# A change to a kernel

A Trainium2 kernel in Tile. Each change is traced through the code before it is run; then its result is given, and at the end why.

## The inputs

The reference program's inputs, by name, type and shape:

~~~text
L0_attn_hidden_states: float32 [2, 1024, 1024]
L0_attn_Wqkv: float32 [3072, 1024]
L0_attn_q_ln_w: float32 [1024]
L0_attn_q_ln_b: float32 [1024]
L0_attn_k_ln_w: float32 [1024]
L0_attn_k_ln_b: float32 [1024]
L0_attn_Wout: float32 [1024, 1024]
L0_ffn_weight_real: float32 [1024, 1024]
L0_ffn_bias: float32 [1024]
~~~

## The kernel

This version passes the check below.

~~~python
from contextlib import ExitStack
import concourse.bass as bass
import concourse.tile as tile
from concourse import mybir
from concourse.masks import make_identity
from concourse._compat import with_exitstack
FP = mybir.dt.float32
FR = mybir.dt.float32r
BF = mybir.dt.bfloat16
AF = mybir.ActivationFunctionType
ALU = mybir.AluOpType
AX = mybir.AxisListType
N_HEADS = 32
HEAD_DIM = 32
CLIP_QKV = 8.0
ALIBI_BIAS_MAX = 8.0
EPS = 1e-5
MASKED = -3.0e38
LOWEST = -3.4e38
@with_exitstack
def parallel_block_kernel(
    ctx: ExitStack,
    tc: tile.TileContext,
    x: bass.AP,
    wqkv_t: bass.AP,
    q_w: bass.AP,
    q_b: bass.AP,
    k_w: bass.AP,
    k_b: bass.AP,
    wout_t: bass.AP,
    wffn_t: bass.AP,
    bias: bass.AP,
    out: bass.AP,
):
    nc = tc.nc
    B, S, D = x.shape
    P = 128
    NT = S // P
    NC = D // P
    HALF = 512
    NH2 = D // HALF
    G = 4
    NQB = S // HALF
    NQ = HALF // P
    LAG = 9
    RING = 28
    AHEAD, BEHIND = 70, 24
    ONE, SHORT, TURN = 0.915, 1.03, 0.55
    BEFORE = 0.4
    PART, FOLD, SWITCH = 0.95 / 512, 0.3 / 512, 0.1
    QK_SCALE = HEAD_DIM ** (-0.5)
    slopes = [2.0 ** (-(h + 1) * ALIBI_BIAS_MAX / N_HEADS) for h in range(N_HEADS)]
    ctx.enter_context(tc.manual_schedule())
    const = ctx.enter_context(tc.tile_pool(name="const", bufs=1))
    pair_pool = ctx.enter_context(tc.tile_pool(name="pair", bufs=2))
    wpool = ctx.enter_context(tc.tile_pool(name="w", bufs=RING))
    group = ctx.enter_context(tc.tile_pool(name="group", bufs=3))
    work = ctx.enter_context(tc.tile_pool(name="work", bufs=2))
    small = ctx.enter_context(tc.tile_pool(name="small", bufs=4))
    dram = ctx.enter_context(tc.tile_pool(name="dram", bufs=2, space=bass.MemoryType.DRAM))
    ps_s = ctx.enter_context(tc.tile_pool(name="ps_s", bufs=7, space=bass.MemoryType.PSUM))
    ps_o = ctx.enter_context(tc.tile_pool(name="ps_o", bufs=1, space=bass.MemoryType.PSUM))
    nc.scalar.preload_act_table_set("natural_log_exp_and_others")
    ident = const.tile([P, P], FP, tag="ident", name="ident")
    make_identity(nc, ident)
    ident_b = const.tile([P, P], BF, tag="ident_b", name="ident_b")
    nc.vector.tensor_copy(ident_b, ident)
    ones_b = const.tile([P, P], BF, tag="ones_b", name="ones_b")
    nc.vector.memset(ones_b, 1.0)
    ones = const.tile([P, HEAD_DIM], FP, tag="ones", name="ones")
    nc.vector.memset(ones, 1.0)
    mean_w = const.tile([P, P], FP, tag="mean_w", name="mean_w")
    nc.vector.memset(mean_w, 1.0 / D)
    eps_t = const.tile([P, 1], FP, tag="eps", name="eps_t")
    nc.vector.memset(eps_t, EPS)
    NO = NT
    rel = const.tile([P, S], FP, tag="rel", name="rel")
    behind = const.tile([P, P], FP, tag="behind", name="behind")
    pos = const.tile([P, G, NQ], FP, tag="pos", name="pos")
    off = const.tile([P, NO], FP, tag="off", name="off")
    kpos = const.tile([P, N_HEADS, NO], FP, tag="kpos", name="kpos")
    inv_q = const.tile([P, NC], FP, tag="inv_q", name="inv_q")
    lnp = const.tile([P, 4, NC], FP, tag="lnp", name="lnp")
    lnq = const.tile([P, 2, NC], FP, tag="lnq", name="lnq")
    shift_b = const.tile([P, NQ, P], BF, tag="shift", name="shift_b")
    def constants():
        for j, src in enumerate((q_w, q_b, k_w, k_b)):
            nc.sync.dma_start(lnp[:, j, :], src)
        yield 0.0
        nc.gpsimd.iota(
            rel,
            pattern=[[1, S]],
            base=-(S - P),
            channel_multiplier=-1,
            allow_small_or_imprecise_dtypes=True,
        )
        nc.gpsimd.affine_select(
            out=rel,
            in_=rel,
            compare_op=ALU.is_ge,
            fill=MASKED,
            base=S - P,
            pattern=[[-1, S]],
            channel_multiplier=1,
        )
        nc.gpsimd.memset(behind, 0.0)
        nc.gpsimd.affine_select(
            out=behind,
            in_=behind,
            compare_op=ALU.is_ge,
            fill=MASKED,
            base=0,
            pattern=[[1, P]],
            channel_multiplier=-1,
        )
        nc.gpsimd.iota(
            pos,
            pattern=[[0, G], [P, NQ]],
            base=-(HALF // 2),
            channel_multiplier=1,
            allow_small_or_imprecise_dtypes=True,
        )
        nc.gpsimd.iota(
            off,
            pattern=[[P, NO]],
            base=-(NT - NT // NQB) * P - HALF // 2,
            channel_multiplier=1,
            allow_small_or_imprecise_dtypes=True,
        )
        for h in range(N_HEADS):
            if h % 2 == 0:
                yield 0.0
            nc.gpsimd.tensor_scalar(kpos[:, h, :], off, slopes[h], None, ALU.mult)
            r0 = HEAD_DIM * (h % G)
            nc.vector.memset(
                inv_q[r0 : r0 + HEAD_DIM, h // G : h // G + 1], QK_SCALE / slopes[h]
            )
        for j in range(2):
            nc.vector.tensor_tensor(lnq[:, j, :], lnp[:, j, :], inv_q, ALU.mult)
        nc.gpsimd.memset(shift_b, 0.0)
    W = {}
    NI = NC // 2
    ORDER = ("11", "21", "t2", "t3", "t4", "t1", "22")
    kept = {}
    todo = []
    room = [0]
    def half(n):
        return slice(n * HALF, (n + 1) * HALF)
    def plan_load(what, block, c, src):
        def do():
            w = wpool.tile([P, HALF], FP, tag="w", name=f"w_{what}_{block}_{c}")
            nc.sync.dma_start(w, src() if callable(src) else src)
            W[what, block, c] = w
        todo.append((1, do))
    def plan_sum(what, to, a, b, c):
        def do():
            more = W[what, b, c]
            if to == "t3":
                w = W.pop((what, b, c))
            else:
                w = wpool.tile([P, HALF], FP, tag="w", name=f"w_{what}_{to}_{c}")
            eng = nc.vector if what == "k0" else nc.gpsimd
            eng.tensor_tensor(w, W[what, a, c], more, ALU.add)
            W[what, to, c] = w
        cost = int((to, c) != ("t4", 0)) if what == "k0" else 1
        if to == "t3":
            cost = int((what, c) == ("k0", 0))
        todo.append((cost, do))
    def plan_store(what, to, c):
        def do():
            name = f"{what[0]}{to}{c}"
            d = dram.tile([P, HALF], FP, tag=f"w{name}", name=f"wd_{name}", bufs=1)
            nc.gpsimd.dma_start(d, W[what, to, c])
            kept[name] = d
        todo.append((0, do))
    def block_of(src, e0, block):
        r = (int(block[0]) - 1) * HALF
        return src[r : r + HALF, e0 : e0 + D][:, half(int(block[1]) - 1)]
    def plan_again(what, src, e0):
        for block in ORDER:
            for c in range(NI):
                if block[0] == "t":
                    at = lambda name=f"{what[0]}{block}{c}": kept[name]
                else:
                    at = block_of(src, e0, block)[c * P : (c + 1) * P, :]
                plan_load(what, block, c, at)
    later = []
    def plan_first(what, src, e0):
        def put(block, c):
            plan_load(what, block, c, block_of(src, e0, block)[c * P : (c + 1) * P, :])
        start = what == "k0"
        for block in ("11", "21"):
            for c in range(NI):
                put(block, c)
                for _ in range(min(2, len(later))):
                    plan_store(*later.pop(0))
        if start:
            for c in range(NI):
                for block in ("12", "22"):
                    put(block, c)
        for c in range(NI + 2):
            if c < NI and not start:
                for block in ("12", "22"):
                    put(block, c)
            if 0 < c <= NI:
                plan_sum(what, "t1", "11", "12", c - 1)
                plan_sum(what, "t2", "22", "t1", c - 1)
                if not start:
                    plan_sum(what, "t3", "22", "12", c - 1)
            if c > 1:
                for to in ("t1", "t2", "t3"):
                    later.append((what, to, c - 2))
            while later and not start:
                plan_store(*later.pop(0))
        if start:
            for c in range(NI):
                plan_sum(what, "t3", "22", "12", c)
        for c in range(NI + 1):
            if c < NI:
                plan_sum(what, "t4", "21", "t2", c)
            if c > 0:
                later.append((what, "t4", c - 1))
            while later and not start:
                plan_store(*later.pop(0))
    for b in range(B):
        for what, e0 in (("k", D), ("q", 0), ("v", 2 * D)):
            (plan_first if b == 0 else plan_again)(f"{what}{b}", wqkv_t, e0)
    sg = {}
    def plan_signs(n, c):
        def do():
            w = wpool.tile([P, HALF], FP, tag="w", name=f"w_f_{n}_{c}")
            nc.sync.dma_start(w, wffn_t[c * P : (c + 1) * P, half(n)])
            W["f", n, c] = w
            sg[n, c] = wpool.tile([P, HALF], FR, tag="w", name=f"sg_{n}_{c}")
        todo.append((2, do))
    for n in range(NH2):
        for c in range(NC):
            plan_signs(n, c)
    plan_again("o", wout_t, 0)
    def load_weights(count):
        room[0] += count
        while todo and todo[0][0] <= room[0]:
            cost, do = todo.pop(0)
            room[0] -= cost
            do()
    done = set()
    sides = []
    def advance_sides():
        time = 0.0
        for s in list(sides):
            cost = next(s, None)
            if cost is None:
                sides.remove(s)
            else:
                time += cost
        return time
    def io_tile(name):
        return work.tile([P, D], FP, tag="io", name=name, bufs=5)
    def raw_tile(name):
        return work.tile([P, D], FP, tag="raw", name=name, bufs=4)
    def half_tile(name):
        return work.tile([P, HALF], FP, tag="half", name=name, bufs=2)
    def score_bank(name):
        return ps_s.tile([P, HALF], FP, tag="s", name=name)
    def fill_tile(name):
        return score_bank(name)
    def tokens(t):
        return slice(t * P, (t + 1) * P)
    kd, qd, vd, od, xd = ({} for _ in range(5))
    for b in range(B):
        for what, d in (("k", kd), ("q", qd), ("o", od)):
            d[b] = dram.tile([NC, P, S], FP, tag=f"{what}d", name=f"{what}d_{b}")
        for p in range(NT // 2):
            xd[b, p] = dram.tile([P, 8, NI, P], FP, tag=f"xd{p}", name=f"xd_{b}_{p}")
        vd[b] = dram.tile([S, D], FP, tag="vd", name=f"vd_{b}")
    A11, A12, A22, S3, S1, S2, S4 = range(7)
    A21 = S3
    FACTOR = {"11": A11, "21": A12, "t2": S2, "t3": S3, "t4": A22, "t1": S1, "22": S4}
    def pair_tile(name):
        return pair_pool.tile([P, 7, NI, P], FP, tag="pair", name=name)
    def add_up(pr, eng, c0, c1):
        def at(k):
            return pr[:, k, c0:c1, :]
        eng.tensor_tensor(at(S1), at(A21), at(A22), ALU.subtract)
        eng.tensor_tensor(at(S2), at(S1), at(A11), ALU.subtract)
        eng.tensor_tensor(at(S4), at(A12), at(S2), ALU.add)
        eng.tensor_tensor(at(S3), at(A11), at(A21), ALU.subtract)
    def seven(pr, name, what, last, take, blocks=ORDER):
        for block in blocks:
            ps = fill_tile(f"mm_{name}_{block}")
            for c in range(NI):
                nc.tensor.matmul(
                    ps,
                    pr[:, FACTOR[block], c, :],
                    W[what, block, c],
                    start=(c == 0),
                    stop=(c == NI - 1),
                )
                if last:
                    load_weights(1)
                if c < NI - 1:
                    yield ONE
            take(block, ps)
            yield ONE
    def combine(name, ra, rb, ready):
        h = {}
        def plus(dst, ps, other):
            nc.vector.tensor_tensor(dst, ps, other, ALU.add)
        def less(dst, ps, other):
            nc.vector.tensor_tensor(dst, ps, other, ALU.subtract)
        def take(block, ps):
            if block == "11":
                h["u"] = half_tile(f"u_{name}")
                nc.scalar.copy(h["u"], ps)
            elif block == "21":
                plus(ra[:, half(0)], ps, h["u"])
            elif block == "t2":
                plus(h["u"], ps, h["u"])
            elif block == "t3":
                h["u3"] = half_tile(f"u3_{name}")
                plus(h["u3"], ps, h["u"])
            elif block == "t4":
                plus(rb[:, half(0)], ps, h["u3"])
            elif block == "t1":
                less(rb[:, half(1)], ps, h.pop("u3"))
                less(h["u"], ps, h["u"])
                ready(1, rb)
            else:
                plus(ra[:, half(1)], ps, h.pop("u"))
                ready(0, ra)
        return take
    def stats_of(src, what):
        stats = small.tile([P, NH2, 6], FP, tag="stats", name=f"stats_{what}")
        for n in range(NH2):
            nc.vector.bn_stats(stats[:, n, :], src[:, half(n)])
        return stats
    def spread(src, stats, what):
        mv = small.tile([P, 2], FP, tag="mv", name=f"mv_{what}")
        nc.vector.bn_aggr(mv, stats.rearrange("p n s -> p (n s)"))
        rstd = small.tile([P, 1], FP, tag="rstd", name=f"rstd_{what}")
        nc.scalar.activation(rstd, mv[:, 1:2], AF.Ln, bias=eps_t)
        nc.scalar.activation(rstd, rstd, AF.Exp, scale=-0.5)
        yield 0.0
        mean, var = mv[:, 0:1], mv[:, 1:2]
        t = small.tile([P, 1], FP, tag="newton", name=f"newton_{what}")
        nc.vector.tensor_scalar(var, var, EPS, -0.5, ALU.add, ALU.mult)
        nc.vector.scalar_tensor_tensor(t, rstd, var, rstd, ALU.mult, ALU.mult)
        nc.vector.scalar_tensor_tensor(rstd, t, 1.5, rstd, ALU.add, ALU.mult)
        nc.vector.scalar_tensor_tensor(t, mean, -1.0, rstd, ALU.mult, ALU.mult)
        yield 0.0
        nc.scalar.activation(src, src, AF.Identity, bias=t, scale=rstd)
    def transposed(src, c0, what):
        ps = ps_s.tile([P, 4, P], FP, tag="s", name=f"tr_{what}_{c0}")
        for j in range(4):
            nc.tensor.transpose(
                ps[:, j, :], src[:, (c0 + j) * P : (c0 + j + 1) * P], ident
            )
        return ps
    pairs = {}
    xin = {}
    def load_x(b, t):
        xin[b, t] = io_tile(f"x_{b}_{t}")
        nc.sync.dma_start(xin[b, t], x[b, tokens(t), :])
    xn = {}
    def normalize_x(b, t):
        what = f"x{b}_{t}"
        xn[b, t] = xin.pop((b, t))
        yield from spread(xn[b, t], stats_of(xn[b, t], what), what)
    def turn_x(b, t):
        p = t // 2
        if t % 2 == 0:
            pairs[b, p] = pair_tile(f"xT_{b}_{p}")
        pr, d = pairs[b, p], xd[b, p]
        src = xn.pop((b, t))
        for c0, k in ((0, (A11, A21)[t % 2]), (NI, (A12, A22)[t % 2])):
            ps = transposed(src, c0, f"x{b}_{t}")
            nc.scalar.copy(pr[:, k, :, :], ps)
            yield TURN
        if t + 2 < NT:
            load_x(b, t + 2)
        if t % 2 == 0:
            nc.gpsimd.dma_start(d[:, 1:3], pr[:, A11 : A12 + 1])
        else:
            nc.gpsimd.dma_start(d[:, 0], pr[:, A21])
            add_up(pr, nc.vector if (b, p) == (0, 0) else nc.gpsimd, 0, NI)
            done.add(("x", b, p))
            yield 0.0
            nc.gpsimd.dma_start(d[:, 3:], pr[:, A22:])
    def layernorm(b, t):
        yield from normalize_x(b, t)
        for _ in range(3):
            yield 0.0
        yield from turn_x(b, t)
    def load_pair(b, p):
        pairs[b, p] = pair_tile(f"xp_{b}_{p}")
        nc.sync.dma_start(pairs[b, p], xd[b, p][:, 1:])
    def clip(rows):
        nc.vector.tensor_scalar(rows, rows, -CLIP_QKV, CLIP_QKV, ALU.max, ALU.min)
    def to_channels(what, b, t, raw, par, at, d):
        name = f"{what}{b}_{t}"
        yield from spread(raw, stats_of(raw, name), name)
        for _ in range(3):
            yield 0.0
        dst = work.tile([P, NC, P], FP, tag="io", name=f"{what}T_{b}_{t}", bufs=5)
        for c0 in range(0, NC, 4):
            tr = transposed(raw, c0, name)
            for c in range(c0, c0 + 4):
                sc, bi = par[:, at, c : c + 1], par[:, at + 1, c : c + 1]
                nc.scalar.activation(
                    dst[:, c, :], tr[:, c - c0, :], AF.Identity, bias=bi, scale=sc
                )
            yield TURN
        nc.gpsimd.dma_start(d[b][:, :, tokens(t)].rearrange("c p s -> p c s"), dst)
        if t == NT - 2:
            done.add((what, b))
    def projected(what, b, ready):
        if what == "k":
            if b == 0:
                load_x(b, 0)
                load_weights(NI)
                load_x(b, 1)
                load_weights(3 * NI)
                yield from normalize_x(b, 0)
            yield from turn_x(b, 0)
            if b == 0:
                yield from normalize_x(b, 1)
                load_weights(2 * NI)
        for p in range(NT // 2):
            more = p + 1 < NT // 2
            if what == "k" and more:
                if p > 0:
                    sides.append(layernorm(b, 2 * p + 2))
            elif what != "k" and more:
                load_pair(b, p + 1)
            elif what in "kq":
                load_pair(b, 0)
            name = f"{what}{b}_{p}"
            rows = [raw_tile(f"{what}raw_{b}_{2 * p + i}") for i in range(2)]
            def clipped(i, src, p=p):
                clip(src)
                ready(2 * p + i, src)
            take = combine(name, *rows, clipped)
            pr = pairs[b, p]
            args = pr, name, f"{what}{b}", not more, take
            yield from seven(*args, ORDER[:1])
            if what == "k" and p == 0:
                yield from turn_x(b, 1)
                if b == 0:
                    load_weights(NI)
                sides.append(layernorm(b, 2))
            yield from seven(*args, ORDER[1:2])
            if what == "k" and more:
                sides.append(layernorm(b, 2 * p + 3))
            assert ("x", b, p) in done
            yield from seven(*args, ORDER[2:])
    def keys_or_queries(what, b):
        par, at, d = (lnp, 2, kd) if what == "k" else (lnq, 0, qd)
        if (what, b) == ("q", 1):
            sides.append(output_weights())
        def ready(t, rows):
            sides.append(to_channels(what, b, t, rows, par, at, d))
        return projected(what, b, ready)
    def values(b):
        if b > 0:
            sides.append(residual())
        def ready(t, rows):
            nc.gpsimd.dma_start(vd[b][tokens(t), :], rows)
            if t == NT - 3 and b + 1 < B:
                for i in range(2):
                    load_x(b + 1, i)
                    sides.append(normalize_x(b + 1, i))
            if t == NT - 2:
                done.add(("v", b))
        return projected("v", b, ready)
    every_tile = [(b, t) for b in range(B) for t in range(NT)]
    def residual():
        for b, t in every_tile:
            nc.sync.dma_start(out[b, tokens(t), :], x[b, tokens(t), :])
            for _ in range(4):
                yield 0.0
    def output_weights():
        parts = {
            "t1": ("11", "12"),
            "t2": ("22", "11", "12"),
            "t3": ("12", "22"),
            "t4": ("21", "22", "11", "12"),
        }
        full = {}
        for n in range(4):
            for to, of in parts.items():
                if n >= len(of):
                    continue
                src = block_of(wout_t, 0, of[n])
                if n == 0:
                    full[to] = dram.tile([HALF, HALF], FP, tag=f"wo{to}", name=f"wd_o{to}", bufs=1)
                    nc.gpsimd.dma_start(full[to], src)
                else:
                    nc.gpsimd.dma_start(full[to], src, accum_op=ALU.add)
                for _ in range(5):
                    yield 0.0
        for to, w in full.items():
            for c in range(NI):
                kept[f"o{to}{c}"] = w[c * P : (c + 1) * P, :]
    def binary_linear():
        order = [(n, c) for n in range(NH2) for c in range(NC)]
        size = {}
        ab = pair_tile("alpha_bias").rearrange("p k c q -> p (k c q)")
        alpha, bias_bc = ab[:, :D], ab[:, D : 2 * D]
        nc.sync.dma_start(bias_bc, bias.partition_broadcast(P))
        def magnitude(a):
            w = W.pop(("f", *order[a]))
            size[a] = raw_tile(f"absw_{a}")[:, :HALF]
            nc.scalar.activation(size[a], w, AF.Abs)
            nc.scalar.activation(sg[order[a]], w, AF.Sign)
            load_weights(1)
        for a in range(3):
            magnitude(a)
        for a, (n, c) in enumerate(order):
            if c == 0:
                ps = fill_tile(f"ps_a_{n}")
            nc.tensor.matmul(
                ps, mean_w, size.pop(a), start=(c == 0), stop=(c == NC - 1)
            )
            if a + 3 < len(order):
                magnitude(a + 3)
            if c == NC - 1:
                nc.vector.tensor_copy(alpha[:, half(n)], ps)
            yield ONE
        every = every_tile
        ready = {}
        def prepare(b, t):
            xt = work.tile([P, NC, P], FP, tag="io", name=f"xt_{b}_{t}", bufs=5)
            d = xd[b, t // 2]
            if t % 2 == 0:
                nc.sync.dma_start(xt.rearrange("p (k c) q -> p k c q", k=2), d[:, 1:3])
            else:
                nc.sync.dma_start(xt[:, :NI], d[:, 0])
                nc.sync.dma_start(xt[:, NI:], d[:, 3])
            yield 0.0
            hl = []
            for c0 in range(0, NC, NI):
                two = raw_tile(f"hl_{b}_{t}_{c0}").rearrange(
                    "p (h c q) -> p h c q", h=2, c=NI
                )
                hl.append(two)
                nc.scalar.copy(two[:, 0].bitcast(FR), xt[:, c0 : c0 + NI, :])
            yield 0.0
            for two, c0 in zip(hl, range(0, NC, NI)):
                nc.vector.tensor_tensor(
                    two[:, 1].bitcast(FR), xt[:, c0 : c0 + NI, :], two[:, 0], ALU.subtract
                )
            ready[b, t] = hl
            nc.gpsimd.dma_start(out[b, tokens(t), :], bias_bc, accum_op=ALU.add)
        for _ in prepare(*every[0]):
            pass
        for a, (b, t) in enumerate(every):
            hl = ready.pop((b, t))
            last = a + 1 == len(every)
            if last:
                prefetch()
            else:
                sides.append(prepare(*every[a + 1]))
            for n in range(NH2):
                ps = fill_tile(f"mm_f{b}_{t}_{n}")
                for m in range(2 * NC):
                    c = m // 2
                    nc.tensor.matmul(
                        ps,
                        hl[c // NI][:, m % 2, c % NI, :].bitcast(FR),
                        sg[n, c],
                        start=(m == 0),
                        stop=(m == 2 * NC - 1),
                    )
                    if last and m % 2 == 1:
                        load_weights(1)
                    if m % 4 == 3 and m < 2 * NC - 1:
                        yield SHORT
                fo = half_tile(f"fo_{b}_{t}_{n}")
                nc.vector.tensor_tensor(fo, ps, alpha[:, half(n)], ALU.mult)
                nc.gpsimd.dma_start(out[b, tokens(t), half(n)], fo, accum_op=ALU.add)
                yield SHORT
    blocks = [(b, qb, g) for b in range(B) for qb in range(NQB) for g in range(NC)]
    outputs = [
        (b, qb, p) for b in range(B) for qb in range(NQB) for p in range(NQ // 2)
    ]
    next_out = [0]
    loaded = {}
    def prefetch():
        if next_out[0] == len(outputs):
            return
        b, qb, p = outputs[next_out[0]]
        final = (b, qb) == blocks[-1][:2]
        parts = NI - final
        if ("o", b, qb, NI + parts - 1) not in done:
            return
        next_out[0] += 1
        t = qb * NQ + 2 * p
        pr = pair_tile(f"ot_{b}_{t}")
        for k, c0, n, u in (
            (A11, 0, NI, t),
            (A21, 0, NI, t + 1),
            (A12, NI, parts, t),
            (A22, NI, parts, t + 1),
        ):
            nc.sync.dma_start(
                pr[:, k, :n, :], od[b][c0 : c0 + n, :, tokens(u)].rearrange("c p s -> p c s")
            )
        def sums():
            yield 0.0
            yield 0.0
            add_up(pr, nc.gpsimd, 0, parts)
        sides.append(sums())
        loaded[b, qb, p] = pr, sides[-1]
    def output():
        for e in outputs:
            b, qb, p = e
            t = qb * NQ + 2 * p
            while e not in loaded or ("o", b, qb, NC - 1) not in done:
                prefetch()
                if ("o", b, qb, NC - 1) not in done:
                    yield None
            pr, sums = loaded.pop(e)
            for _ in sums:
                pass
            if (b, qb) == blocks[-1][:2]:
                ot = st["ot", b, qb, NC - 1]
                for k, i in ((A12, 0), (A22, 1)):
                    nc.vector.tensor_copy(pr[:, k, NI - 1, :], ot[:, tokens(2 * p + i)])
                add_up(pr, nc.vector, NI - 1, NI)
            def ready(i, rows, b=b, t=t):
                nc.gpsimd.dma_start(out[b, tokens(t + i), :], rows, accum_op=ALU.add)
            rows = [raw_tile(f"or_{b}_{t + i}") for i in range(2)]
            take = combine(f"o{b}_{t}", *rows, ready)
            mine = next_out[0]
            for cost in seven(pr, f"o{b}_{t}", "o", False, take):
                if next_out[0] == mine:
                    prefetch()
                yield cost
    def pieces():
        for b in range(B):
            yield from keys_or_queries("k", b)
            yield from keys_or_queries("q", b)
            yield from values(b)
        yield from binary_linear()
        yield from output()
    left = {"pieces": pieces(), "time": 0.0, "odd": False}
    def fill(time):
        left["time"] += time
        while left["time"] > 0.0:
            cost = next(left["pieces"], None)
            if cost is None:
                left["time"] = 0.0
                break
            left["odd"] = not left["odd"]
            left["time"] -= cost + (0.0 if left["odd"] else advance_sides())
    def fill_until(what):
        while what not in done:
            left["time"] = 0.0
            fill(0.01)
    st = {}
    def load_keys(b, qb, g):
        q = group.tile([P, HALF], FP, tag="q", name=f"qg_{b}_{qb}_{g}", bufs=5)
        nc.sync.dma_start(q, qd[b][g][:, half(qb)])
        k = []
        for n in range(qb + 1):
            k.append(group.tile([P, HALF], FP, tag="k", name=f"kg_{b}_{qb}_{g}_{n}", bufs=6))
            nc.sync.dma_start(k[n], kd[b][g][:, half(n)])
        st["q", b, qb, g], st["k", b, qb, g] = q, k
    def load_values(b, qb, g):
        v = []
        for n in range(qb + 1):
            v.append(
                group.tile([P, NQ, P], FP, tag="v", name=f"vg_{b}_{qb}_{g}_{n}", bufs=4)
            )
            nc.sync.dma_start(
                v[n],
                vd[b][half(n), g * P : (g + 1) * P].rearrange("(t p) d -> p t d", p=P),
            )
        st["v", b, qb, g] = v
    def open_block(*block):
        st[("mx",) + block] = small.tile(
            [P, G, NQ], FP, tag="mx", name="mx_{}_{}_{}".format(*block), bufs=3
        )
    def first_units(qb):
        units = []
        for i in range(qb * NQ, (qb + 1) * NQ):
            for k0 in range(0, (i + 1) * P, HALF):
                units.append([(i, k0, min(HALF, (i + 1) * P - k0))])
        return paired(units, lambda r: r[2])
    def second_units(qb):
        return paired(
            [[(kt, max(kt * P - qb * HALF, 0))] for kt in range((qb + 1) * NQ)],
            lambda r: HALF - r[1],
        )
    def paired(units, size):
        full = [u for u in units if size(u[0]) == HALF]
        rest = sorted((u for u in units if size(u[0]) < HALF), key=lambda u: -size(u[0]))
        out = []
        while rest:
            u = rest.pop(0)
            for w in rest:
                if size(u[0]) + size(w[0]) == HALF:
                    rest.remove(w)
                    u = u + w
                    break
            out.append(u)
        return full + out
    def first_scores(b, qb, g, unit):
        q = st["q", b, qb, g]
        name = "s1_{}_{}_{}_{}".format(b, g, *unit[0][:2])
        banks = [score_bank(f"{name}_{j}") for j in range(G)]
        c0 = 0
        for i, k0, n in unit:
            k = st["k", b, qb, g][k0 // HALF]
            for j in range(G):
                r = slice(32 * j, 32 * j + 32)
                nc.tensor.matmul(
                    banks[j][:, c0 : c0 + n],
                    q[r, tokens(i - qb * NQ)],
                    k[r, :n],
                    start=True,
                    stop=True,
                )
            c0 += n
        for j in range(G):
            c0 = 0
            for i, k0, n in unit:
                at = i - qb * NQ
                o0 = S - (i + 1) * P + k0
                m = st["mx", b, qb, g][:, j, at : at + 1]
                sums = work.tile(
                    [P, HALF], FP, tag="sums", name=f"sums{name}_{j}_{c0}", bufs=1
                )
                nc.vector.tensor_tensor_reduce(
                    out=sums[:, :n],
                    in0=banks[j][:, c0 : c0 + n],
                    in1=rel[:, o0 : o0 + n],
                    scale=1.0,
                    scalar=LOWEST if k0 == 0 else m,
                    op0=ALU.add,
                    op1=ALU.max,
                    accum_out=m,
                )
                c0 += n
    def shifts(b, qb, g):
        mx = st.pop(("mx", b, qb, g))
        sh = small.tile([P, G, NQ], FP, tag="sh", name=f"sh_{b}_{qb}_{g}", bufs=2)
        nc.gpsimd.tensor_tensor(sh, mx, pos, ALU.add)
        nc.gpsimd.tensor_scalar(sh, sh, -1.0, None, ALU.mult)
        sb = shift_b.rearrange("p i (j r) -> p j i r", j=G)
        for n in range(3):
            nc.gpsimd.tensor_copy(sb[:, :, :, n], sh)
            if n < 2:
                nc.gpsimd.tensor_tensor(sh, sh, sb[:, :, :, n], ALU.subtract)
        yield True
        ps = ps_s.tile([P, NQ, P], BF, tag="s", name=f"trs_{b}_{qb}_{g}")
        for i in range(NQ):
            nc.tensor.transpose(ps[:, i, :], shift_b[:, i, :], ident_b)
        rows = small.tile([P, HALF], BF, tag="rows", name=f"rows_{b}_{qb}_{g}", bufs=4)
        nc.scalar.copy(rows, ps.rearrange("p i q -> p (i q)"))
        st["rows", b, qb, g] = rows
    def second_scores(b, qb, g, unit):
        q, rows = st["q", b, qb, g], st["rows", b, qb, g]
        name = f"{b}_{g}_{qb}_{unit[0][0]}"
        banks = [score_bank(f"s2_{name}_{j}") for j in range(G)]
        c0 = 0
        for kt, q0 in unit:
            k = st["k", b, qb, g][kt // NQ]
            c1 = c0 + HALF - q0
            for j in range(G):
                r = slice(32 * j, 32 * j + 32)
                nc.tensor.matmul(
                    banks[j][:, c0:c1],
                    k[r, tokens(kt % NQ)],
                    q[r, q0:],
                    start=(c0 == 0),
                    stop=False,
                )
            c0 = c1
        c0 = 0
        for kt, q0 in unit:
            c1 = c0 + HALF - q0
            for j in range(G):
                r = slice(32 * j, 32 * j + 3)
                nc.tensor.matmul(
                    banks[j][:, c0:c1],
                    ones_b[r, :],
                    rows[r, q0:],
                    start=False,
                    stop=(c1 == HALF or (kt, q0) == unit[-1]),
                )
            c0 = c1
        for j in range(G):
            c0 = 0
            for kt, q0 in unit:
                if kt >= qb * NQ:
                    at = banks[j][:, c0 : c0 + P]
                    nc.vector.tensor_tensor(at, at, behind, ALU.add)
                c0 += HALF - q0
        for j in range(G):
            h = g * G + j
            pT = work.tile([P, HALF], FP, tag="pT", name=f"pT_{name}_{j}", bufs=16)
            c0 = 0
            for kt, q0 in unit:
                c1 = c0 + HALF - q0
                a = kt - qb * NQ + NT - NQ
                nc.scalar.activation(
                    pT[:, c0:c1],
                    banks[j][:, c0:c1],
                    AF.Exp,
                    bias=kpos[:, h, a : a + 1],
                    scale=slopes[h],
                )
                c0 = c1
            st["pT", name, j] = pT
            if unit[0][0] == 0:
                st["sum", b, qb, g, j] = pT
                continue
            c0 = 0
            for kt, q0 in unit:
                c1 = c0 + HALF - q0
                part_sum = st["sum", b, qb, g, j][:, q0:]
                late = (b, qb, g) == blocks[-1] and kt > NT // 2
                eng = nc.vector if late else nc.gpsimd
                eng.tensor_tensor(part_sum, part_sum, pT[:, c0:c1], ALU.add)
                c0 = c1
    def weigh_values(b, qb, g, unit, last):
        name = f"{b}_{g}_{qb}_{unit[0][0]}"
        opening = unit[0][0] == 0
        if opening:
            st["o"] = ps_o.tile([P, HALF], FP, tag="o", name=f"o_{b}_{g}_{qb}")
        po = st["o"]
        c0 = 0
        for kt, q0 in unit:
            v = st["v", b, qb, g][kt // NQ]
            c1 = c0 + HALF - q0
            for j in range(G):
                nc.tensor.matmul(
                    po[32 * j : 32 * j + 32, q0:],
                    v[:, kt % NQ, 32 * j : 32 * j + 32],
                    st["pT", name, j][:, c0:c1],
                    start=opening,
                    stop=last and (kt, q0) == unit[-1],
                )
            c0 = c1
        for j in range(G):
            del st["pT", name, j]
        if last:
            ot = work.tile([P, HALF], FP, tag="ot", name=f"o_{b}_{g}_{qb}")
            nc.scalar.copy(ot, st.pop("o"))
            st["ot", b, qb, g] = ot
    def divide(b, qb, g):
        ps = score_bank(f"den_{b}_{g}_{qb}")
        for j in range(G):
            nc.tensor.matmul(
                ps[32 * j : 32 * j + 32, :],
                ones,
                st.pop(("sum", b, qb, g, j)),
                start=True,
                stop=True,
            )
        inv = work.tile([P, HALF], FP, tag="inv", name=f"inv_{b}_{g}_{qb}", bufs=1)
        nc.scalar.activation(inv, ps, AF.Ln)
        nc.scalar.activation(inv, inv, AF.Exp, scale=-1.0)
        ot = st["ot", b, qb, g]
        if (b, qb, g) == blocks[-1]:
            nc.vector.tensor_tensor(ot, ot, inv, ALU.mult)
        else:
            nc.gpsimd.tensor_tensor(ot, ot, inv, ALU.mult)
            nc.gpsimd.dma_start(od[b][g][:, half(qb)], ot)
        done.add(("o", b, qb, g))
    first, second, opens, closes, weighs, ends = [], [], {}, {}, {}, {}
    for b, qb, g in blocks:
        opens[len(first)] = b, qb, g
        weighs[len(second) + LAG] = b, qb, g
        first += [(b, qb, g, unit) for unit in first_units(qb)]
        second += [(b, qb, g, unit) for unit in second_units(qb)]
        ends[len(second) - 1] = b, qb, g
        closes[len(first)] = b, qb, g
    steps = len(first) + LAG + 1
    def time_of(n):
        time = 0.0
        if n < len(first):
            time += sum(r[2] for r in first[n][3]) * PART + SWITCH
        for m, part_ in ((n - LAG, PART + FOLD), (n - LAG - 1, PART)):
            if 0 <= m < len(second):
                time += sum(HALF - r[1] for r in second[m][3]) * part_ + SWITCH
        return time
    middle = len(first) // B + LAG
    proj = NT // 2 * len(ORDER) * NI * ONE
    shares = []
    for n0, n1, fills in (
        (0, middle, 3 * proj + AHEAD * ONE + 6 * NT * TURN),
        (middle, steps, 1.5 * proj + 2 * NC * ONE + B * NT * 8 * SHORT - BEHIND * ONE),
    ):
        shares.append((fills + sum(time_of(n) for n in range(n0, n1))) / (n1 - n0))
    sides.append(constants())
    fill_until(("q", 0))
    load_keys(*blocks[0])
    fill(proj - AHEAD * ONE)
    chains = []
    for n in range(steps + 1):
        if n + 3 in opens:
            block = opens[n + 3]
            fill_until(("q", block[0]))
            load_keys(*block)
        if n + 2 in weighs:
            block = weighs[n + 2]
            fill_until(("v", block[0]))
            load_values(*block)
        if n in opens:
            open_block(*opens[n])
        if n < len(first):
            first_scores(*first[n])
        closing = shifts(*closes[n]) if n in closes else None
        if closing:
            next(closing)
        m = n - LAG
        if m - 2 in ends:
            divide(*ends[m - 2])
        free = max(shares[n >= middle] - time_of(n), 0.0)
        fill(free * BEFORE)
        if 0 <= m - 1 < len(second):
            weigh_values(*second[m - 1], m - 1 in ends)
        if 0 <= m < len(second):
            second_scores(*second[m])
        for c in chains:
            next(c, None)
        chains = [closing] if closing else []
        fill(free * (1.0 - BEFORE))
    fill(float("inf"))
_OUT = ((2, 1024, 1024), "float32")
def kernel(**inputs):
    import numpy as _np
    import concourse.bacc as _bacc
    import concourse.tile as _tile
    from concourse import mybir as _mybir
    from concourse.bass_utils import run_bass_kernel_spmd as _run
    def given(name):
        return _np.asarray(inputs[name])
    def columns(name):
        return _np.ascontiguousarray(given(name).reshape(-1, 128).T)
    def transposed(name):
        return _np.ascontiguousarray(given(name).T)
    laid = {
        "x": _np.ascontiguousarray(given("L0_attn_hidden_states")),
        "wqkv_t": transposed("L0_attn_Wqkv"),
        "q_w": columns("L0_attn_q_ln_w"),
        "q_b": columns("L0_attn_q_ln_b"),
        "k_w": columns("L0_attn_k_ln_w"),
        "k_b": columns("L0_attn_k_ln_b"),
        "wout_t": transposed("L0_attn_Wout"),
        "wffn_t": transposed("L0_ffn_weight_real"),
        "bias": _np.ascontiguousarray(given("L0_ffn_bias")),
    }
    nc = _bacc.Bacc("TRN2", target_bir_lowering=False, num_devices=1)
    arrays, args = {}, []
    for name, a in laid.items():
        arrays[f"in_{name}_dram"] = a
        args.append(
            nc.dram_tensor(
                f"in_{name}_dram", a.shape, _mybir.dt.from_np(a.dtype), kind="ExternalInput"
            ).ap()
        )
    shape, dtype = _OUT
    args.append(
        nc.dram_tensor(
            "out_dram", shape, _mybir.dt.from_np(_np.dtype(dtype)), kind="ExternalOutput"
        ).ap()
    )
    with _tile.TileContext(nc) as tc:
        parallel_block_kernel(tc, *args)
    r = _run(nc, [arrays], core_ids=[0])
    return r.results[0]["out_dram"]
~~~

## The check

Each version is built for the chip and then run in the instruction-level simulator with its race detector on. The run must end, and the outputs must be finite and agree with the reference within bounds. A version can fail by a data race, a semaphore race, a deadlock, NaN or inf, wrong values, a read of memory that it has not written, or a refusal by the build. The simulator fills memory that was never written with NaN and refuses most reads of bytes that still belong to an earlier tile. Tile gives a tile its slot at its first write; tiles of one tag take their slots in the order in which the code first writes them, while other ready work may be reordered; a deadlock over slots is found when the kernel is built.

## Change 1, to the kernel above

~~~diff
--- before.py
+++ after.py
@@ -681,16 +681,18 @@
         st[("mx",) + block] = small.tile(
             [P, G, NQ], FP, tag="mx", name="mx_{}_{}_{}".format(*block), bufs=3
         )
-    def first_units(qb):
+    def first_units(block):
+        qb = block[1]
         units = []
         for i in range(qb * NQ, (qb + 1) * NQ):
             for k0 in range(0, (i + 1) * P, HALF):
-                units.append([(i, k0, min(HALF, (i + 1) * P - k0))])
-        return paired(units, lambda r: r[2])
-    def second_units(qb):
+                units.append([(block, i, k0, min(HALF, (i + 1) * P - k0))])
+        return paired(units, lambda r: r[3])
+    def second_units(block):
+        qb = block[1]
         return paired(
-            [[(kt, max(kt * P - qb * HALF, 0))] for kt in range((qb + 1) * NQ)],
-            lambda r: HALF - r[1],
+            [[(block, kt, max(kt * P - qb * HALF, 0))] for kt in range((qb + 1) * NQ)],
+            lambda r: HALF - r[2],
         )
     def paired(units, size):
         full = [u for u in units if size(u[0]) == HALF]
@@ -705,18 +707,23 @@
                     break
             out.append(u)
         return full + out
-    def first_scores(b, qb, g, unit):
-        q = st["q", b, qb, g]
-        name = "s1_{}_{}_{}_{}".format(b, g, *unit[0][:2])
+    def in_order(units_of):
+        out = []
+        for a, b in zip(blocks[0::2], blocks[1::2]):
+            left, right = units_of(a), units_of(b)
+            out += left[:-1] + [left[-1] + right[-1]] + right[:-1]
+        return out
+    def first_scores(unit):
+        name = "s1_{}_{}_{}_{}_{}".format(*unit[0][0], *unit[0][1:3])
         banks = [score_bank(f"{name}_{j}") for j in range(G)]
         c0 = 0
-        for i, k0, n in unit:
-            k = st["k", b, qb, g][k0 // HALF]
+        for block, i, k0, n in unit:
+            q, k = st[("q",) + block], st[("k",) + block][k0 // HALF]
             for j in range(G):
                 r = slice(32 * j, 32 * j + 32)
                 nc.tensor.matmul(
                     banks[j][:, c0 : c0 + n],
-                    q[r, tokens(i - qb * NQ)],
+                    q[r, tokens(i - block[1] * NQ)],
                     k[r, :n],
                     start=True,
                     stop=True,
@@ -724,19 +731,21 @@
             c0 += n
         for j in range(G):
             c0 = 0
-            for i, k0, n in unit:
-                at = i - qb * NQ
+            for block, i, k0, n in unit:
+                at = i - block[1] * NQ
                 o0 = S - (i + 1) * P + k0
-                m = st["mx", b, qb, g][:, j, at : at + 1]
+                m = st[("mx",) + block][:, j, at : at + 1]
                 sums = work.tile(
                     [P, HALF], FP, tag="sums", name=f"sums{name}_{j}_{c0}", bufs=1
                 )
+                opened = ("max", block, j, i) in st
+                st["max", block, j, i] = True
                 nc.vector.tensor_tensor_reduce(
                     out=sums[:, :n],
                     in0=banks[j][:, c0 : c0 + n],
                     in1=rel[:, o0 : o0 + n],
                     scale=1.0,
-                    scalar=LOWEST if k0 == 0 else m,
+                    scalar=m if opened else LOWEST,
                     op0=ALU.add,
                     op1=ALU.max,
                     accum_out=m,
@@ -759,13 +768,12 @@
         rows = small.tile([P, HALF], BF, tag="rows", name=f"rows_{b}_{qb}_{g}", bufs=4)
         nc.scalar.copy(rows, ps.rearrange("p i q -> p (i q)"))
         st["rows", b, qb, g] = rows
-    def second_scores(b, qb, g, unit):
-        q, rows = st["q", b, qb, g], st["rows", b, qb, g]
-        name = f"{b}_{g}_{qb}_{unit[0][0]}"
+    def second_scores(unit):
+        name = "{}_{}_{}_{}".format(*unit[0][0], unit[0][1])
         banks = [score_bank(f"s2_{name}_{j}") for j in range(G)]
         c0 = 0
-        for kt, q0 in unit:
-            k = st["k", b, qb, g][kt // NQ]
+        for block, kt, q0 in unit:
+            q, k = st[("q",) + block], st[("k",) + block][kt // NQ]
             c1 = c0 + HALF - q0
             for j in range(G):
                 r = slice(32 * j, 32 * j + 32)
@@ -778,7 +786,8 @@
                 )
             c0 = c1
         c0 = 0
-        for kt, q0 in unit:
+        for block, kt, q0 in unit:
+            rows = st[("rows",) + block]
             c1 = c0 + HALF - q0
             for j in range(G):
                 r = slice(32 * j, 32 * j + 3)
@@ -787,23 +796,24 @@
                     ones_b[r, :],
                     rows[r, q0:],
                     start=False,
-                    stop=(c1 == HALF or (kt, q0) == unit[-1]),
+                    stop=(c1 == HALF or (block, kt, q0) == unit[-1]),
                 )
             c0 = c1
         for j in range(G):
             c0 = 0
-            for kt, q0 in unit:
-                if kt >= qb * NQ:
+            for block, kt, q0 in unit:
+                if kt >= block[1] * NQ:
                     at = banks[j][:, c0 : c0 + P]
                     nc.vector.tensor_tensor(at, at, behind, ALU.add)
                 c0 += HALF - q0
+        parts = []
         for j in range(G):
-            h = g * G + j
             pT = work.tile([P, HALF], FP, tag="pT", name=f"pT_{name}_{j}", bufs=16)
             c0 = 0
-            for kt, q0 in unit:
+            for n, (block, kt, q0) in enumerate(unit):
+                h = block[2] * G + j
                 c1 = c0 + HALF - q0
-                a = kt - qb * NQ + NT - NQ
+                a = kt - block[1] * NQ + NT - NQ
                 nc.scalar.activation(
                     pT[:, c0:c1],
                     banks[j][:, c0:c1],
@@ -811,51 +821,49 @@
                     bias=kpos[:, h, a : a + 1],
                     scale=slopes[h],
                 )
+                if j == 0:
+                    parts.append((block, kt, q0, []))
+                parts[n][3].append(pT[:, c0:c1])
                 c0 = c1
-            st["pT", name, j] = pT
-            if unit[0][0] == 0:
-                st["sum", b, qb, g, j] = pT
+        mine = [p for p in parts if p[0] == parts[0][0]] + st.pop("waiting", [])
+        st["waiting"] = [p for p in parts if p[0] != parts[0][0]]
+        st["parts", unit[0]] = mine
+        for block, kt, q0, pT in mine:
+            if kt == 0:
+                st[("sum",) + block] = pT
                 continue
-            c0 = 0
-            for kt, q0 in unit:
-                c1 = c0 + HALF - q0
-                part_sum = st["sum", b, qb, g, j][:, q0:]
-                late = (b, qb, g) == blocks[-1] and kt > NT // 2
+            for j in range(G):
+                part_sum = st[("sum",) + block][j][:, q0:]
+                late = block == blocks[-1] and kt > NT // 2
                 eng = nc.vector if late else nc.gpsimd
-                eng.tensor_tensor(part_sum, part_sum, pT[:, c0:c1], ALU.add)
-                c0 = c1
-    def weigh_values(b, qb, g, unit, last):
-        name = f"{b}_{g}_{qb}_{unit[0][0]}"
-        opening = unit[0][0] == 0
-        if opening:
-            st["o"] = ps_o.tile([P, HALF], FP, tag="o", name=f"o_{b}_{g}_{qb}")
-        po = st["o"]
-        c0 = 0
-        for kt, q0 in unit:
-            v = st["v", b, qb, g][kt // NQ]
-            c1 = c0 + HALF - q0
+                eng.tensor_tensor(part_sum, part_sum, pT[j], ALU.add)
+    def weigh_values(unit, last):
+        parts = st.pop(("parts", unit[0]))
+        for n, (block, kt, q0, pT) in enumerate(parts):
+            if kt == 0:
+                st["o"] = ps_o.tile([P, HALF], FP, tag="o", name="o_{}_{}_{}".format(*block))
+            po = st["o"]
+            v = st[("v",) + block][kt // NQ]
             for j in range(G):
                 nc.tensor.matmul(
                     po[32 * j : 32 * j + 32, q0:],
                     v[:, kt % NQ, 32 * j : 32 * j + 32],
-                    st["pT", name, j][:, c0:c1],
-                    start=opening,
-                    stop=last and (kt, q0) == unit[-1],
-                )
-            c0 = c1
-        for j in range(G):
-            del st["pT", name, j]
+                    pT[j],
+                    start=(kt == 0),
+                    stop=(last is not None and n + 1 == len(parts)),
+                )
         if last:
-            ot = work.tile([P, HALF], FP, tag="ot", name=f"o_{b}_{g}_{qb}")
+            ot = work.tile([P, HALF], FP, tag="ot", name="ot_{}_{}_{}".format(*last))
             nc.scalar.copy(ot, st.pop("o"))
-            st["ot", b, qb, g] = ot
+            st[("ot",) + last] = ot
     def divide(b, qb, g):
         ps = score_bank(f"den_{b}_{g}_{qb}")
+        total = st.pop(("sum", b, qb, g))
         for j in range(G):
             nc.tensor.matmul(
                 ps[32 * j : 32 * j + 32, :],
                 ones,
-                st.pop(("sum", b, qb, g, j)),
+                total[j],
                 start=True,
                 stop=True,
             )
@@ -869,22 +877,23 @@
             nc.gpsimd.tensor_tensor(ot, ot, inv, ALU.mult)
             nc.gpsimd.dma_start(od[b][g][:, half(qb)], ot)
         done.add(("o", b, qb, g))
-    first, second, opens, closes, weighs, ends = [], [], {}, {}, {}, {}
-    for b, qb, g in blocks:
-        opens[len(first)] = b, qb, g
-        weighs[len(second) + LAG] = b, qb, g
-        first += [(b, qb, g, unit) for unit in first_units(qb)]
-        second += [(b, qb, g, unit) for unit in second_units(qb)]
-        ends[len(second) - 1] = b, qb, g
-        closes[len(first)] = b, qb, g
+    first, second = in_order(first_units), in_order(second_units)
+    opens, closes, weighs, ends = {}, {}, {}, {}
+    for block in blocks:
+        mine = [n for n, u in enumerate(first) if block in [r[0] for r in u]]
+        opens[mine[0]] = block
+        closes[mine[-1] + 1] = block
+        mine = [n for n, u in enumerate(second) if block in [r[0] for r in u]]
+        weighs[mine[0] + LAG] = block
+        ends[mine[-1]] = block
     steps = len(first) + LAG + 1
     def time_of(n):
         time = 0.0
         if n < len(first):
-            time += sum(r[2] for r in first[n][3]) * PART + SWITCH
+            time += sum(r[3] for r in first[n]) * PART + SWITCH
         for m, part_ in ((n - LAG, PART + FOLD), (n - LAG - 1, PART)):
             if 0 <= m < len(second):
-                time += sum(HALF - r[1] for r in second[m][3]) * part_ + SWITCH
+                time += sum(HALF - r[2] for r in second[m]) * part_ + SWITCH
         return time
     middle = len(first) // B + LAG
     proj = NT // 2 * len(ORDER) * NI * ONE
@@ -896,14 +905,12 @@
         shares.append((fills + sum(time_of(n) for n in range(n0, n1))) / (n1 - n0))
     sides.append(constants())
     fill_until(("q", 0))
-    load_keys(*blocks[0])
+    for n in range(3):
+        if n in opens:
+            load_keys(*opens[n])
     fill(proj - AHEAD * ONE)
     chains = []
     for n in range(steps + 1):
-        if n + 3 in opens:
-            block = opens[n + 3]
-            fill_until(("q", block[0]))
-            load_keys(*block)
         if n + 2 in weighs:
             block = weighs[n + 2]
             fill_until(("v", block[0]))
@@ -911,7 +918,7 @@
         if n in opens:
             open_block(*opens[n])
         if n < len(first):
-            first_scores(*first[n])
+            first_scores(first[n])
         closing = shifts(*closes[n]) if n in closes else None
         if closing:
             next(closing)
@@ -921,12 +928,16 @@
         free = max(shares[n >= middle] - time_of(n), 0.0)
         fill(free * BEFORE)
         if 0 <= m - 1 < len(second):
-            weigh_values(*second[m - 1], m - 1 in ends)
+            weigh_values(second[m - 1], ends.get(m - 1))
         if 0 <= m < len(second):
-            second_scores(*second[m])
+            second_scores(second[m])
         for c in chains:
             next(c, None)
         chains = [closing] if closing else []
+        if n + 3 in opens:
+            block = opens[n + 3]
+            fill_until(("q", block[0]))
+            load_keys(*block)
         fill(free * (1.0 - BEFORE))
     fill(float("inf"))
 _OUT = ((2, 1024, 1024), "float32")
~~~

### Trace

**Step 1. Hunks in order.**
- `first_units`/`second_units` take a block and put it in each piece; indices shift by one.
- `in_order` joins the last unit of each even block with the last unit of the next, and the right block's remaining units follow.
- `first_scores` picks q, k and mx per piece. The reduce seed becomes `m if opened else LOWEST`.
- `second_scores` picks q, k and rows per piece. Tag `pT` stays at 16 slots, and a `waiting` list holds the right block's piece.
- `weigh_values` uses `parts`, PSUM tag `o` (1 slot) and tag `ot` (2).
- `divide` pops one list of four sums.
- `opens/closes/weighs/ends` are recomputed from membership.
- The prologue loads keys for opens 0..2. In the loop `load_keys` moves from the top of the step to after `second_scores`. Tags `q` (5 slots) and `k` (6 slots) are unchanged.

**Step 2. Units.**
For qb=0, first units are [i3], [i2,i0], [i1], and the lone one has 256 columns. A pair becomes 5 units: L 0,1, joined 2, R 3,4. For qb=1 there are 7 units per block, with lone (5,512,256). A pair becomes 13, joined at 6. Second units have the same counts, with lone kt2 or kt6 at 256 columns. Each joined unit fills exactly 512 columns. `len(first)` is 4·5+4·13 per batch, 144 in all; `second` matches.

**Step 3. Is the right block's maximum seeded correctly?**
For qb=1 the right block meets i=5, k0=512 first. `opened` is False there, so LOWEST is used, and the later (5,0) piece takes `m`. All four columns of mx are written before `closes`. This holds.

**Step 4. PSUM bits in a joined bank.**
In the first pass each piece is one complete matmul with `start=True`. The second piece clears bits, not data, as the Trainium skill's PSUM page states. In the second pass only c0=0 starts. The right columns find clear bits and overwrite, and the rows matmuls then add. The numbers are sound.

**Step 5. Are rows of the right block there for the joined unit?**
For a qb=1 pair at s, R closes at s+13 and its rows are made at the end of s+14. The joined second unit runs at step s+6+9=s+15, one step later. For qb=0, R closes at s+5, rows come at s+6, and use is at s+11. `rows` has 4 slots: tile times are 4,6,9,11,14 with last uses 11,13,16, so the fifth tile at 14 finds the first finished.

**Step 6. Waiting pieces.**
The joined unit keeps L's piece in `mine` and R's in `waiting`. The next unit is R kt0, so its list is [kt0, kt2]. kt0 sets `sum` and opens `o` before kt2 adds. L has already been copied by `last`. pT live sets peak at sum(4)+held(4)+new(4)=12, under 16. One `o` slot is enough, because L's copy precedes R's opening.

**Step 7. mx and v slots.**
mx has at most two live, of 3. For v at qb=1, L loads at s+7 and is last used at s+16; R loads at s+13 and is last used at s+22; the next L loads at s+20. Four tiles are live, of 4. At the qb change R' loads at s+18, after its predecessors' uses at s+12 and s+14. These fit.

**Step 8. q slots: is one free at each load?**
The old code at qb=0 loaded block i at step 3i−3 and last used it at 3i+11. Block i+5 loaded at the top of 3i+12, so five slots fitted exactly.
Now L_i opens at 5i and loads at the end of 5i−3. Its last unit is the joined one, index 5i+2, at step 5i+11. R_i opens at 5i+2, loads at the end of 5i−1, and is last used at 5i+13.
Loads by step: L0 and R0 in the prologue, then L1 at 2, R1 at 4, L2 at 7, R2 at 9. At the end of step 9, L0, R0, L1, R1 and L2 are all still to be read by `q[r, q0:]`, L0 first of them to finish, at step 11. The sixth tile, R2, has no slot. This recurs: L3 loads at 12 (R0 until 13), R3 at 14 (L1 until 16), and L4 at 17 (R1 until 18).

**Step 9. k slots.**
L4 needs two tiles at step 17. R1 (until 18), L2, R2, L3 and R3 are live, so the first new tile takes the sixth slot and `k[1]` has none. This is a second shortage. Moving the load to the end of the step does not reach step 18.

**Step 10. Does the shortage close a cycle, or only delay?**
The q write is `nc.sync.dma_start`, under `manual_schedule`. Its wait stands on the issuing sequencer, as the Trainium skill's DMA page says of semaphore waits, so sync loads coded behind it stand too. The release needs TensorE to reach `second_scores` two steps on. If a load without a slot stalls every queue, the cycle is immediate at step 9. If only the sync queue stalls, the question is what TensorE needs from loads behind it.
In steps 9 to 11 the fill is k1. `load_x(1, 4)` may fall in the window, but its statistics come near the end of pair 0, roughly after step 11, so that window probably survives.

**Step 11. Batch 1 windows.**
L at open 82 loads at 79, while the previous R is used until 80. Open 84 loads at 81 against 83; 87 at 84 against 85; 89 at 86 against 88; 92 at 89 against 90. By the shares, `binary_linear` starts near step 78 and its `prepare` calls near 81, then about every 2.3 steps. `prepare` issues xt on sync, and ScalarE copies it about one fill turn later. A stalled xt holds ScalarE in its FIFO, then the Exp calls and four of the seven `s` banks. TensorE then cannot get through the next `first_scores`, so q is never released. Whether a call lands in a window is close, but several windows are open.

**Step 12. Remaining places.**
The prologue loads both blocks that open in 0..2. `ot` for the last block is still under `("ot",)+last`. `divide` follows `ends` by two units, after all sums are added. No wrong value or unordered access appears.

**Step 13. Weighing.**
Values, bits and ordering trace clean. The fault is slot pressure: five q slots against six overlapping lifetimes at step 9, and k short at step 17. The exact treatment of a blocked first write under `manual_schedule` is not shown. If only the sync queue stalls, survival depends on timing in `binary_linear`. The forecast is a deadlock over the q slots, found at the build; a pass is the alternative.

Verdict before the run: it deadlocks (chance of passing: 27 in 100).

### Result

The version deadlocked.

~~~text
DeadlockException: Deadlock detected!
Tile qg_1_0_5_8699 (needed by I-8700, InstDMACopy from kernel.py::663) is waiting for a slot of tag 'q' of pool 'group' (bufs=5); all of that tag's slots are held by qg_1_0_0_7650, qg_1_0_1_7770, qg_1_0_2_8051, qg_1_0_3_8219, qg_1_0_4_8498.
Tile s1_1_0_4_2_0_2_8831 (needed by I-8835, InstMatmult from kernel.py::724) is waiting for a slot of tag 's' of pool 'ps_s' (bufs=7); all of that tag's slots are held by mm_f0_0_1_8760, s1_1_0_4_2_0_0_8829, s1_1_0_4_2_0_1_8830, s2_1_0_0_1_0_8770, s2_1_0_0_1_1_8771, s2_1_0_0_1_2_8772, s2_1_0_0_1_3_8773.
If the tiles on a line above must be live at the same time, raise bufs= for their tag or give some of them another tag.
  line 982, in kernel: with _tile.TileContext(nc) as tc:
~~~

## Trying a fix

Step 11 found it: `qg_1_0_5` is the load at step 81, against 83. The five holders, `qg_1_0_0` to `qg_1_0_4`, are all still due reads; `s1_1_0_4_2_0_2`, of step 83, stands ahead of the read that frees `qg_1_0_0`. Step 9's `k` shortage needs mending too.

~~~diff
--- before.py
+++ after.py
@@ -906,5 +906,5 @@
     sides.append(constants())
     fill_until(("q", 0))
-    for n in range(3):
+    for n in range(1):
         if n in opens:
             load_keys(*opens[n])
@@ -935,6 +935,6 @@
             next(c, None)
         chains = [closing] if closing else []
-        if n + 3 in opens:
-            block = opens[n + 3]
+        if n + 1 in opens:
+            block = opens[n + 1]
             fill_until(("q", block[0]))
             load_keys(*block)
~~~

Loading at the end of the step before opening puts `qg_1_0_5` after step 83's `second_scores`, the last reader of `qg_1_0_0`. Recounted over both batches, including the changes of `qb`, at most five `q` and six `k` tiles are live, so each load waits only on earlier code. The prologue loads only block 0, avoiding a double load of block 1. Both tags end exactly full, and a later fault in `binary_linear` or `output` could have been hidden; a pass is likely. Chance of passing: 86 in 100.

The patched version gave wrong values.

~~~text
output 0 (2, 1024, 1024): relative error 1.191e-01 (under 2e-2 is asked for); farthest at (1, 794, 902): 18.893539428710938 for -18.28685188293457
~~~

### A second try, on top of the first

Change 1's deadlock is gone; a fault that it hid now shows. `sum` is no copy: `st[("sum",) + block] = pT` names the right block's `kt` 0 tile, which `weigh_values` still has to read. The joined unit leaves the right block's lone piece in `waiting`, and `mine` appends it to that very `kt` 0 unit. So `second_scores` adds `kt` 2 or 6 into the tile, and only the next step's `weigh_values` multiplies it by values: `v` of `kt` 0 also gets the later tile's weights, while the denominator stays right. For `qb` 1 this strikes `q0` 256 on, tokens from 768; token 794 fits. Step 6 missed this. The waiting piece must skip the opening unit and join the one after, whose `second_scores` follows that weighing.

~~~diff
--- before.py
+++ after.py
@@ -826,6 +826,9 @@
                 parts[n][3].append(pT[:, c0:c1])
                 c0 = c1
-        mine = [p for p in parts if p[0] == parts[0][0]] + st.pop("waiting", [])
-        st["waiting"] = [p for p in parts if p[0] != parts[0][0]]
+        mine = [p for p in parts if p[0] == parts[0][0]]
+        held = st.pop("waiting", [])
+        if parts[0][1] != 0:
+            mine, held = mine + held, []
+        st["waiting"] = held + [p for p in parts if p[0] != parts[0][0]]
         st["parts", unit[0]] = mine
         for block, kt, q0, pT in mine:
~~~

The held piece joins the right block's second unit of its own, which exists for both `qb` values, so its add comes after `weigh_values` has read `kt` 0 and before `divide`. The joined tiles live one step longer: a sum, the held tiles and the new ones make 12 `pT` tiles of 16. Every part is still weighed and summed once, and `stop` still falls on the last. The value loads keep their lifetimes. Another hidden fault is possible but unlikely. Chance of passing: 92 in 100.

The patched version passed the check.

The run confirms that both faults are gone for the check; the patched version was not run on a chip. The patch cures them: slots free in code already written, and the tile of `kt` 0 is weighed before its first add. It gives up two of the three steps of lead for `load_keys`, and holds joined `pT` tiles one step longer. The prologue's `range(1)` was not tested alone.

## Why change 1 failed

As the section on the check states, a tile takes its slot at its first write, so a load can proceed only if the read that frees a slot does not wait on work queued behind that load. Before the change five `q` slots fitted exactly, each load following the last read. The second rule: a tile reused in place as a sum must have each read that needs its first contents coded before the first add, while a read of the total, as in `divide`, comes after the last; one-block units ensured that.

On a chip. The build stops while the instructions are being ordered, so no program exists and nothing reaches a chip.

The trace in hindsight. Steps 8 and 11 decided the first fault. The message settles step 10's doubt: the build got past batch 0's windows and stopped in batch 1, as step 11 feared. Step 11's start near step 78 was an estimate.

Step 6, "before kt2 adds", checks the add against the opening of `sum` and `o`, and not against the weighing of kt0. So step 12, "No wrong value", and step 13, "Values, bits and ordering trace clean", are false.

Step 9's k shortage is real on paper, not named by the message. The patched version lacks it: the two-tile load falls at the end of step 19, when R1 is finished.

To carry over. When a change joins work units of neighbouring blocks under manual scheduling, tabulate each tile's load step and last-use step against `bufs`, and ask what else queues behind a load that must wait. Also check that each read that needs the first contents of a tile reused in place as a sum is coded before its first add.
